# Projection phase regrouped into steps of eight row tiles, with PSUM banks, lags and waits reassigned

A Trainium2 kernel in raw Bass, reviewed for correctness before it was run.

## The reference

~~~python
import numpy as np
import jax
import jax.numpy as jnp
def _softmax(x, axis=-1):
    return jax.nn.softmax(x, axis=axis)
def _gelu(x):
    return jax.nn.gelu(x, approximate=True)
def _silu(x):
    return jax.nn.silu(x)
def _sigmoid(x):
    return jax.nn.sigmoid(x)
def _layernorm(x, axis=-1, eps=1e-05):
    m = jnp.mean(x, axis=axis, keepdims=True)
    v = jnp.var(x, axis=axis, keepdims=True)
    return (x - m) / jnp.sqrt(v + eps)
def _scatter_add(tgt, idx, src, axis=0):
    return tgt.at[idx].add(src)
def _segment_sum(src, seg, n):
    return jax.ops.segment_sum(src, seg, n)
kernel_name = 'mk_adj_preln_d1_adj_r2_0e4020'
def setup_inputs(seed: int=0):
    np.random.seed(seed)
    _w = jnp.asarray
    def _rec_inputs():
        import jax
        import jax.numpy as jnp
        _gk = jax.random.key(seed)
        x = -0.000929 + 1 * jax.random.normal(jax.random.fold_in(_gk, 1), (8192, 128), jnp.float32)
        _a = jax.random.bernoulli(jax.random.fold_in(_gk, 2), 0.000976562, (8192, 8192))
        _a = jnp.logical_or(_a, jnp.swapaxes(_a, -1, -2))
        _a = jnp.logical_or(_a, jnp.eye(8192, dtype=bool))
        _af = _a.astype(jnp.float32)
        adj = _af
        return (x, adj)
    x, adj = _rec_inputs()
    def _L0_gnn_setup():
        import jax, jax.numpy as jnp
        import numpy as np
        ALPHA = 0.2
        NEG_INF = -9000000000000000.0
        LN_EPS = 1e-05
        N = 2048
        IN_F = 128
        OUT_F = 128
        HEADS = 4
        HEAD_DIM = OUT_F // HEADS
        EDGE_PROB = 0.02
        key = jax.random.key(seed)
        kx, ka, kw, kav = jax.random.split(key, 4)
        x = jax.random.normal(kx, (N, IN_F), dtype=jnp.float32)
        adj = jax.random.bernoulli(ka, EDGE_PROB, (N, N)).astype(jnp.float32)
        adj = jnp.maximum(adj, jnp.eye(N, dtype=jnp.float32))
        def xavier(k, shape, gain=1.414):
            fan_in, fan_out = (shape[0], shape[1])
            bound = gain * np.sqrt(6.0 / (fan_in + fan_out))
            return jax.random.uniform(k, shape, jnp.float32, -bound, bound)
        W = xavier(kw, (IN_F, OUT_F))
        a = xavier(kav, (2 * HEAD_DIM, 1))
        gamma = jnp.ones((OUT_F,), dtype=jnp.float32)
        beta = jnp.zeros((OUT_F,), dtype=jnp.float32)
        return {'x': x, 'adj': adj, 'W': W, 'a': a, 'gamma': gamma, 'beta': beta}
    _L0_gnn_all = _L0_gnn_setup()
    _L0_gnn_in = {k: v for k, v in _L0_gnn_all.items() if k in ('W', 'a', 'gamma', 'beta')}
    del _L0_gnn_all
    return {'x': x, 'adj': adj, 'L0_gnn_W': _L0_gnn_in['W'], 'L0_gnn_a': _L0_gnn_in['a'], 'L0_gnn_gamma': _L0_gnn_in['gamma'], 'L0_gnn_beta': _L0_gnn_in['beta']}
def reference(x, adj, L0_gnn_W, L0_gnn_a, L0_gnn_gamma, L0_gnn_beta):
    import jax
    import jax.numpy as jnp
    def _L0_gnn_ref(x, adj, W, a, gamma, beta):
        import jax, jax.numpy as jnp
        import numpy as np
        ALPHA = 0.2
        NEG_INF = -9000000000000000.0
        LN_EPS = 1e-05
        N = 2048
        IN_F = 128
        OUT_F = 128
        HEADS = 4
        HEAD_DIM = OUT_F // HEADS
        EDGE_PROB = 0.02
        n = x.shape[0]
        head_dim = a.shape[0] // 2
        heads = W.shape[1] // head_dim
        h = (x @ W).reshape(n, heads, head_dim)
        src = jnp.einsum('nhd,d->nh', h, a[:head_dim, 0])
        dst = jnp.einsum('nhd,d->nh', h, a[head_dim:, 0])
        e = src[:, :, None] + dst.T[None, :, :]
        e = jnp.where(e > 0, e, ALPHA * e)
        mask = adj[:, None, :] > 0
        e = jnp.where(mask, e, NEG_INF)
        attn = jax.nn.softmax(e, axis=-1)
        out = jnp.einsum('nhm,mhd->nhd', attn, h)
        out = out.reshape(n, heads * head_dim)
        mu = jnp.mean(out, axis=-1, keepdims=True)
        var = jnp.var(out, axis=-1, keepdims=True)
        out = (out - mu) / jnp.sqrt(var + LN_EPS) * gamma + beta
        return out
    h = jnp.maximum(_layernorm(x, axis=-1), 0.0)
    x = x + _L0_gnn_ref(h, adj, L0_gnn_W, L0_gnn_a, L0_gnn_gamma, L0_gnn_beta)
    return x
_drawn_inputs = setup_inputs
def setup_inputs(seed=0):
    import zlib
    import numpy as np
    out = dict(_drawn_inputs(seed))
    spreads = {'L0_gnn_gamma': (1.0, 0.2), 'L0_gnn_beta': (0.0, 0.1)}
    factors = {}
    for name, (base, spread) in spreads.items():
        noise = np.random.default_rng([zlib.crc32(name.encode()), seed]).standard_normal(out[name].shape)
        drawn = base * np.exp(spread * noise) if base else spread * noise
        out[name] = jnp.asarray(drawn.astype(out[name].dtype))
    for name, factor in factors.items():
        out[name] = (out[name] * factor).astype(out[name].dtype)
    return out
~~~

## The kernel before

This version passed the check below.

Parts that the change does not touch are left out, as marked.

~~~python
import math
import concourse.bass as bass
from concourse import mybir
from contextlib import ExitStack
RMAX = bass.bass_isa.ReduceOp.max
def kernel_body(nc, x, adj, W, a, gamma, beta, out):
    fp32 = mybir.dt.float32
    bf16 = mybir.dt.bfloat16
    fp16 = mybir.dt.float16
    ALU = mybir.AluOpType
    ACT = mybir.ActivationFunctionType
    AX = mybir.AxisListType
    P = 128
    N, F = x.shape
    HD = a.shape[0] // 2
    H = W.shape[1] // HD
    HA = HD + 1
    NT = N // P
    EPS = 1e-5
    SLOPE = 0.2
    RANGE = 14.0
    H_LOW, H_HIGH = 2.0 ** -3, 2.0 ** 5
    PG = 4
    PSTEPS = NT // PG
    SG = 8
    SSTEPS = NT // SG
    IB = 4
    BI = IB * P
    BLOCKS = N // BI
    CJ = 2
    LJ = 4
    NBUF = 4
    CPL = LJ // CJ
    CHUNKS = NT // CJ
    LOADS = NT // LJ
    WC = 4 * HA
    LO = 2048.0
    SCALE = 21 * math.log(2.0)
    DEEP = 4
    STATS_AT = 8
    FLUSH_AT = 2
    ZH = H - 1
    ctx = ExitStack()
    with ctx:
        def sb(name, shape, dt):
            return ctx.enter_context(nc.sbuf_tensor(name, shape, dt))
        def sem(name):
            return ctx.enter_context(nc.semaphore(name))
        weights = sb("weights", [P, NT, H, WC], fp16)
        adj_in = sb("adj_in", [P, NBUF, IB, LJ * P], fp32)
        maskA = sb("maskA", [P, DEEP, CJ, BI], fp16)
        maskB = sb("maskB", [P, 2, H, CJ, BI], fp16)
        below = sb("below", [P, DEEP, ZH, CJ, BI], bf16)
        s_rows = sb("s_rows", [P, 2, H, BI], fp32)
        hbig = sb("hbig", [P, NT * H * HA], fp32)
        haug = hbig[:, :].rearrange("p (t h c) -> p t h c", h=H, c=HA)
        sd = sb("sd", [P, 2 * H, NT], fp32)
        negd = sb("negd", [P, NT, H], fp32)
        coefs = sb("coefs", [P, NT, H, 2], fp32)
        expU = sb("expU", [P, NT, H], fp32)
        expV = sb("expV", [P, NT, H], fp32)
        ident = sb("ident", [P, P], fp32)
        ident16 = sb("ident16", [P, P], bf16)
        ones = sb("ones", [P, P], fp32)
        zero16 = sb("zero16", [1, 512], fp16)
# ... lines 66 to 72 left out
        xin = wf[:, 0:NT * F].rearrange("p (t f) -> p t f", f=F)
        hn = wf[:, NT * F:2 * NT * F].rearrange("p (t f) -> p t f", f=F)
        place = [0]
        def take(n):
            place[0] += n
            assert place[0] <= zf.shape[1]
            return zf[:, place[0] - n:place[0]]
        hnT = take(2 * PG * P).rearrange("p (s t n) -> p s t n", s=2, n=P)
        Wsb = take(F)
        WT = take(F)
        WA = take(2 * H)
# ... lines 84 to 92 left out
        WG = 4
        WSTEPS = NT // WG
        XN = WG * H * HA
        XW = 4
# ... lines 97 to 102 left out
        LN_FLOATS = 4 * IB * F + 10 * IB
        def ln_buffers(region, at):
            def rows(k, n=1):
                return region[:, at + k * IB * F:at + (k + n) * IB * F]
            st = at + 4 * IB * F
            return {
                "feat": rows(0).rearrange("p (i f) -> p i f", f=F),
                "yout": rows(1).rearrange("p (i f) -> p i f", f=F),
                "x_res": rows(2, 2).rearrange("p (s i f) -> p s i f", s=2, f=F),
                "stats": region[:, st:st + 6 * IB].rearrange("p (i c) -> p i c", c=6),
                "mv": region[:, st + 6 * IB:st + 8 * IB].rearrange("p (i c) -> p i c", c=2),
                "lnst": region[:, st + 8 * IB:st + 10 * IB].rearrange("p (k i) -> p k i", i=IB),
            }
        e = 0
        sums = hbig[:, 0:IB * H * 2 * HA].rearrange("p (i h k c) -> p i h k c", h=H, k=2, c=HA)
        e += IB * H * 2 * HA
        lows = hbig[:, e:e + IB * H * 2 * HA].rearrange("p (i h k c) -> p i h k c", h=H, k=2, c=HA)
        e += IB * H * 2 * HA
        uu = hbig[:, e:e + IB * H * HA].rearrange("p (i h c) -> p i h c", h=H, c=HA)
        e += IB * H * HA
        vv = hbig[:, e:e + IB * H * HA].rearrange("p (i h c) -> p i h c", h=H, c=HA)
        e += IB * H * HA
        ln_fast = ln_buffers(hbig[:, :], e)
        e += LN_FLOATS
        feat, x_res = ln_fast["feat"], ln_fast["x_res"]
        e0 = hbig[:, e:e + IB * H].rearrange("p (i h) -> p i h", h=H)
        e += IB * H
        assert e <= NT * H * HA
        logits = wf[:, 0:N]
        probs = wf[:, N:2 * N]
        cap = adj_in[:, :, :, :].rearrange("p a b c -> p (a b c)")[:, 0:N]
        d_rows = s_rows[:, :, :, :].rearrange("p a b c -> p (a b c)")
        DC = N // 2
        ln_gen = ln_buffers(bf, 0)
        probsT = maskA[:, :, :, :].bitcast(fp32).rearrange("p s u i -> p s (u i)")
        TG = 4
        GROUPS = NT // TG
        neg_max = small[:, 38:39]
        denom = small[:, 39:40]
        inv_denom = small[:, 40:41]
        flag = sb("flag", [P, 1], mybir.dt.int32)
        psum = ctx.enter_context(nc.psum_tensor("psum", [P, 8, 512], fp32))
        bank = [psum[:, i] for i in range(8)]
        ptr = [bank[0], bank[1]]
        ph = [bank[2], bank[3]]
        psd = [bank[4], bank[6]]
        pmisc = bank[5]
        accA = [bank[i][:, 0:3 * WC].rearrange("p (h c) -> p h c", c=WC) for i in range(IB)]
        accB = [bank[4 + i][:, 0:2 * WC].rearrange("p (i c) -> p i c", c=WC) for i in range(IB // 2)]
        turned = [bank[6 + s][:, :].bitcast(bf16).rearrange("p (u i) -> p u i", i=BI) for s in range(2)]
        def copies(dst, z, q):
            yield (dst[:, 2 * q:2 * q + 2, 0:3].rearrange("p i h k c -> p i (h k) c"),
                   psum[:, 2 * q:2 * q + 2, 0:3 * WC].rearrange("p i (g z c) -> p i g z c", z=2, c=HA)[:, :, :, z])
            yield (dst[:, 2 * q:2 * q + 2, 3],
                   psum[:, 4 + q, 0:2 * WC].rearrange("p (i k z c) -> p i k z c", k=2, z=2, c=HA)[:, :, :, z])
        def acc(it, h):
            return accA[it][:, h, :] if h < 3 else accB[it // 2][:, it % 2, :]
        sd_dram = nc.dram_tensor("sd_scratch", [2 * H, N], fp32, kind="Internal").ap()
        w_loaded = sem("w_loaded")
        consts_loaded = sem("consts_loaded")
        a_loaded = sem("a_loaded")
        consts_made = sem("consts_made")
        asd_clear = sem("asd_clear")
        ones_made = sem("ones_made")
        wt_turned = sem("wt_turned")
        wt_copied = sem("wt_copied")
        wa_made = sem("wa_made")
        wa_copied = sem("wa_copied")
        x_loaded = [sem(f"x_loaded{i}") for i in range(SSTEPS)]
        stats_made = sem("stats_made")
        moments_made = sem("moments_made")
        norm_made = sem("norm_made")
        hn_made = sem("hn_made")
        hn_turned = sem("hn_turned")
        hnT_copied = sem("hnT_copied")
        h_made = sem("h_made")
        h_copied = sem("h_copied")
        hmax_made = sem("hmax_made")
        s_turned = sem("s_turned")
        s_copied = sem("s_copied")
        sd_stored = sem("sd_stored")
        col_max = sem("col_max")
        all_max = sem("all_max")
        bias_made = sem("bias_made")
        exps_made = sem("exps_made")
        expU_negated = sem("expU_negated")
        y_made = sem("y_made")
        coefs_made = sem("coefs_made")
# ... lines 191 to 234 left out
        def _(sp):
            x_v = x.rearrange("(t p) f -> p t f", p=P)
            sp.dma_start(Wsb, W).then_inc(w_loaded, 16)
            sp.wait_ge(asd_clear, 1)
            a_v = a.rearrange("(k d) o -> k d o", k=2)
            for h in range(H):
                for k in range(2):
                    sp.dma_start(Asd[h * HD:(h + 1) * HD, k * H + h:k * H + h + 1], a_v[k]).then_inc(a_loaded, 16)
            for g in range(1, SSTEPS):
                sp.dma_start(xin[:, g * SG:(g + 1) * SG], x_v[:, g * SG:(g + 1) * SG, :]).then_inc(x_loaded[g], 16)
# ... lines 245 to 282 left out
        def _(pool):
# ... lines 284 to 287 left out
            nc.gpsimd.memset(epsc, EPS)
            nc.gpsimd.memset(ident[:, :], 0.0).then_inc(pool_step, 1)
            pool.wait_ge(pool_step, 1)
            nc.gpsimd.affine_select(out=ident[:, :], in_=ident[:, :], compare_op=ALU.not_equal, fill=1.0,
                                    base=0, pattern=[[-1, P]], channel_multiplier=1).then_inc(pool_step, 1)
            pool.wait_ge(pool_step, 2)
            pool.sem_clear(pool_step)
            nc.gpsimd.tensor_copy(ident16[:, :], ident[:, :]).then_inc(consts_made, 1)
            nc.gpsimd.memset(mone, -1.0)
            nc.gpsimd.memset(zero16[:, :], 0.0)
            nc.gpsimd.memset(ones[:, :], 1.0)
            nc.gpsimd.memset(haug[:, :, :, HD:HA], 1.0).then_inc(ones_made, 1)
            for g in range(SSTEPS):
                ts = slice(g * SG, (g + 1) * SG)
# ... lines 302 to 330 left out
            def combine(b):
# ... lines 332 to 338 left out
                step(nc.gpsimd.tensor_tensor(uu, sums[:, :, :, 0], sums[:, :, :, 1], ALU.add))
                step(nc.gpsimd.tensor_scalar(e0, uu[:, :, :, HD], 0.0, None, ALU.is_equal))
                step(nc.gpsimd.tensor_tensor(vv, hs_b, over(e0, HA), ALU.mult))
                step(nc.gpsimd.tensor_tensor(uu, uu, vv, ALU.add))
                step(nc.gpsimd.tensor_tensor(e0, uu[:, :, :, HD], mone.rearrange("p (i h) -> p i h", h=H), ALU.pow))
                pool.sem_clear(pool_step)
                nc.gpsimd.tensor_tensor(feat.rearrange("p i (h c) -> p i h c", c=HD), uu[:, :, :, 0:HD],
                                        over(e0, HD), ALU.mult).then_inc(feat_made, 1)
            takes = fast(pool)
            with pool.If(takes > 0):
                pool.wait_ge(hsum_copied, 1)
                pool.wait_ge(coefs_made, 1)
                nc.gpsimd.memset(feat, 0.0).then_inc(feat_made, 1)
                with pool.Fori(0, BLOCKS // 2) as bp:
                    for half in range(2):
                        pool.wait_ge(x_res_loaded[half], bp * 16 + 16)
                        combine(bp * 2 + half)
                        finish(bp * 2 + half, half, ln_fast)
            with pool.Else():
                with pool.Fori(0, BLOCKS) as b:
                    pool.wait_ge(x_res_loaded[0], b * 16 + 16)
                    finish(b, 0, ln_gen)
        @block.vector
        def _(dve):
            dve.sem_inc(masks_made, DEEP)
            dve.sem_inc(maskA_made, 1)
            dve.wait_ge(wt_turned, 1)
            nc.vector.tensor_copy(WT, pmisc[:, 0:F]).then_inc(wt_copied, 1)
            dve.wait_ge(wa_made, 1)
            nc.vector.tensor_copy(WA, pmisc[:, F:F + 2 * H]).then_inc(wa_copied, 1)
            for g in range(SSTEPS):
                dve.wait_ge(x_loaded[g], 16)
                for t in range(g * SG, (g + 1) * SG):
                    last = nc.vector.bn_stats(stats[:, t], xin[:, t])
                last.then_inc(stats_made, 1)
                dve.wait_ge(stats_made, g + 1)
                for t in range(g * SG, (g + 1) * SG):
                    last = nc.vector.bn_aggr(mv[:, t], stats[:, t])
                last.then_inc(moments_made, 1)
            def max_h(st):
                dve.wait_ge(h_copied, st + 1)
                nc.vector.tensor_reduce(hmax[:, st:st + 1], haug[:, st * PG:(st + 1) * PG, :, 0:HD], axis=AX.XYZ, op=ALU.max,
                                        apply_absolute_value=True).then_inc(hmax_made, 1)
            LAG = 3
            for st in range(PSTEPS + LAG):
                if st < PSTEPS:
                    dve.wait_ge(hn_turned, st + 1)
                    if st >= 2:
                        dve.wait_ge(h_made, st - 1)
                    nc.vector.tensor_copy(hnT[:, st % 2], ptr[st % 2].rearrange("p (t n) -> p t n", n=P)).then_inc(hnT_copied, 1)
                if st >= LAG:
                    max_h(st - LAG)
            dve.wait_ge(h_copied, PSTEPS)
            dve.wait_ge(hmax_made, PSTEPS)
            nc.vector.tensor_reduce(small[:, 0:H], sd[:, H:2 * H, :], axis=AX.X, op=ALU.max).then_inc(col_max, 1)
            nc.vector.tensor_reduce(small[:, H:2 * H], sd[:, H:2 * H, :], axis=AX.X, op=ALU.min, negate=True).then_inc(col_max, 1)
            nc.vector.tensor_reduce(small[:, 2 * H:2 * H + 1], hmax, axis=AX.X, op=ALU.max).then_inc(col_max, 1)
            dve.wait_ge(s_turned, 1)
            nc.vector.tensor_copy(sd_st, pmisc[:, 0:4 * P].rearrange("p (k n) -> p k n", n=P)).then_inc(s_copied, 1)
            nc.vector.tensor_scalar(negd[:, :, :].rearrange("p t h -> p h t"), sd[:, H:2 * H, :], -1.0, None, ALU.mult)
            dve.wait_ge(all_max, 1)
            nc.vector.tensor_scalar(small[:, 56:60], small[:, 16:16 + H], -1.0, SCALE, ALU.mult, ALU.add)
            nc.vector.tensor_scalar(small[:, 60:64], small[:, 16:16 + H], -SLOPE, SCALE, ALU.mult, ALU.add).then_inc(bias_made, 1)
            for h in range(H):
                nc.vector.tensor_scalar(yv[:, 0, h], sd[:, h, :], small[:, 16 + h:17 + h], 0.0, ALU.add, ALU.min)
                last = nc.vector.tensor_scalar(yv[:, 1, h], sd[:, h, :], small[:, 16 + h:17 + h], 0.0, ALU.add, ALU.max)
            last.then_inc(y_made, 1)
            step = chain_on(dve, dve_step)
            nc.vector.tensor_scalar(small[:, 36:37], small[:, 24:25], H_HIGH, None, ALU.is_le)
            nc.vector.tensor_scalar(small[:, 37:38], small[:, 24:25], H_LOW, None, ALU.is_ge)
            step(nc.vector.tensor_tensor(small[:, 32:36], small[:, 16:16 + H], small[:, 16 + H:16 + 2 * H], ALU.add))
            step(nc.vector.tensor_scalar(small[:, 32:36], small[:, 32:36], RANGE, None, ALU.is_le))
            step(nc.vector.tensor_reduce(small[:, 41:42], small[:, 32:38], axis=AX.X, op=ALU.min))
            nc.vector.tensor_copy(flag[:, :], small[:, 41:42]).then_inc(flag_made, 1)
            dve.sem_clear(dve_step)
            def row_stats(buf):
                for i in range(IB):
                    last = nc.vector.bn_stats(buf["stats"][:, i], buf["feat"][:, i])
                last.then_inc(feat_stats, 1)
            def row_moments(buf):
                dve.wait_ge(feat_stats, 1)
                dve.sem_clear(feat_stats)
                for i in range(IB):
                    last = nc.vector.bn_aggr(buf["mv"][:, i], buf["stats"][:, i])
                last.then_inc(feat_moments, 1)
            def general():
                dve.wait_ge(coefs_made, 1)
                dve.wait_ge(sd_stored, 16)
                dve.sem_inc(gen_d_used, 1)
                dve.sem_inc(gen_feat, 1)
                dve.sem_inc(feat_moments, 1)
                BIG = 9e15
                with dve.Fori(0, BLOCKS) as b:
                    with dve.Fori(0, IB) as i:
# ... lines 433 to 439 left out
                        with dve.Fori(0, H) as h:
                            m = t * H + h
                            step = chain_on(dve, dve_step)
                            for c in range(2):
                                part = logits[:, c * DC:(c + 1) * DC]
                                dve.wait_ge(gen_d, m * 32 + (c + 1) * 16)
                                nc.vector.tensor_scalar(part, d_rows, sd[:, bass.ds(h, 1), bass.ds(t, 1)].squeeze(2), None,
                                                        ALU.add).then_inc(gen_d_used, 1)
                                dve.wait_ge(gen_d_used, m * 2 + (c + 2))
                                step(nc.vector.scalar_tensor_tensor(part, part, SLOPE, part, ALU.mult, ALU.max))
                                step(nc.vector.tensor_tensor(part, part, cap[:, c * DC:(c + 1) * DC], ALU.min))
                            nc.vector.tensor_reduce(neg_max, logits, axis=AX.X, op=ALU.max, negate=True).then_inc(gen_logits, 1)
                            dve.sem_clear(dve_step)
                            for g in range(GROUPS):
                                dve.wait_ge(gen_turned, m * GROUPS + (g + 1))
                                if g >= 2:
                                    dve.wait_ge(gen_multiplied, m * GROUPS + (g - 1))
                                nc.vector.tensor_copy(probsT[:, g % 2], bank[6 + g % 2][:, :]).then_inc(gen_copied, 1)
                            dve.wait_ge(gen_summed, m + 1)
                            step = chain_on(dve, dve_step)
                            step(nc.vector.reciprocal(inv_denom, denom))
                            dve.sem_clear(dve_step)
                            nc.vector.tensor_scalar(ln_gen["feat"][:, bass.ds(i, 1), bass.ds(h * HD, HD)].squeeze(1), bank[0][:, 0:HD],
                                                    inv_denom, None, ALU.mult).then_inc(gen_feat, 1)
                    dve.wait_ge(gen_feat, b * (IB * H) + (IB * H + 1))
# ... lines 465 to 467 left out
            with dve.If(takes > 0):
# ... lines 469 to 471 left out
                with dve.Fori(0, WSTEPS // 2) as g2:
                    for q in range(2):
                        g = g2 * 2 + q
                        for k, ex in enumerate((expU, expV)):
                            nc.vector.tensor_tensor(xw[2 * q + k], haug[:, bass.ds(g * WG, WG)],
                                                    ex[:, bass.ds(g * WG, WG), :].unsqueeze(3).broadcast_to([P, WG, H, HA]),
                                                    ALU.mult).then_inc(scaled, 1)
# ... lines 479 to 490 left out
                def edges(c, k):
                    dve.wait_ge(tile_turned, c + (2 * NBUF + 1))
                    dve.wait_ge(masks_used, c + 1)
                    nc.vector.tensor_scalar(maskA[:, k % DEEP], turned[k % 2], 0.0, 1.0, ALU.is_le, ALU.subtract).then_inc(maskA_made, 1)
                def masks(c, k, half, next_edges=True):
                    dve.wait_ge(masks_used, c + (DEEP - 1))
                    dve.wait_ge(maskA_made, c + 2)
# ... lines 498 to 500 left out
                                                       maskA[:, k % DEEP, u], ALU.is_lt, ALU.logical_and)
                    if next_edges:
                        edges(c + 1, k + 1)
                    dve.wait_ge(below_made, c + 1)
                    nc.vector.tensor_tensor(maskB[:, k % 2, H - ZH:H].rearrange("p h u i -> p h (u i)"),
                                            below[:, k % DEEP].rearrange("p h u i -> p h (u i)"),
                                            maskA[:, k % DEEP].rearrange("p u i -> p (u i)").unsqueeze(1).broadcast_to([P, ZH, CJ * BI]),
                                            ALU.logical_and).then_inc(masks_made, 1)
                def flush(b):
                    dve.wait_ge(masks_used, b * CHUNKS + DEEP)
                    dve.wait_ge(acc_read, b + 1)
                    for dst, src in copies(sums, 0, 1):
                        nc.vector.tensor_copy(dst, src)
                    for dst, src in copies(lows, 1, 1):
                        last = nc.vector.tensor_scalar(dst, src, 1.0 / LO, None, ALU.mult)
                    last.then_inc(acc_copied, 1)
                def attend(b, half, loads, last=False):
                    dve.wait_ge(rows_loaded[half], loads)
                    for k in range(CHUNKS):
                        masks(b * CHUNKS + k, k, half, next_edges=not (last and k == CHUNKS - 1))
                        if k == 0:
                            flush(b)
                        if k == STATS_AT:
                            dve.wait_ge(feat_made, b + 1)
                            row_stats(ln_fast)
                        if k == STATS_AT + 1:
                            row_moments(ln_fast)
                edges(0, 0)
                with dve.Fori(0, BLOCKS // 2 - 1) as bp:
                    for half in range(2):
                        attend(bp * 2 + half, half, bp * 16 + 16)
                for half in range(2):
                    attend(BLOCKS - 2 + half, half, 8 * BLOCKS, last=half == 1)
                flush(BLOCKS)
                dve.wait_ge(feat_made, BLOCKS + 1)
                row_stats(ln_fast)
                row_moments(ln_fast)
            with dve.Else():
                general()
        @block.scalar
        def _(act):
            act.dma_start(xin[:, 0:SG], x.rearrange("(t p) f -> p t f", p=P)[:, 0:SG, :]).then_inc(x_loaded[0], 16)
            LAG = 3
            for st in range(PSTEPS + LAG):
                if st < PSTEPS:
                    act.wait_ge(norm_made, st * PG // SG + 1)
                    for t in range(st * PG, (st + 1) * PG):
                        last = nc.scalar.activation(hn[:, t], xin[:, t], ACT.Relu, bias=nmr[:, t:t + 1], scale=rstd[:, t:t + 1])
                    last.then_inc(hn_made, 1)
                if st >= LAG:
                    t0 = (st - LAG) * PG
                    act.wait_ge(h_made, st - LAG + 1)
                    nc.scalar.activation(haug[:, t0:t0 + PG, :, 0:HD],
                                         ph[(st - LAG) % 2].rearrange("p (t h c) -> p t h c", h=H, c=HD), ACT.Copy)
                    nc.scalar.activation(sd[:, :, t0:t0 + PG], psd[(st - LAG) % 2][:, 0:PG * 2 * H].rearrange("p (t c) -> p c t", c=2 * H),
                                         ACT.Copy).then_inc(h_copied, 1)
            act.wait_ge(bias_made, 1)
            for h in range(H):
                nc.scalar.activation(expU[:, :, h], sd[:, H + h, :], ACT.Exp, bias=small[:, 56 + h:57 + h])
                last = nc.scalar.activation(expV[:, :, h], sd[:, H + h, :], ACT.Exp, bias=small[:, 60 + h:61 + h], scale=SLOPE)
            last.then_inc(exps_made, 1)
            act.wait_ge(y_made, 1)
            nc.scalar.activation(coefs[:, :, :, 0].rearrange("p t h -> p h t"), yv[:, 0], ACT.Exp, scale=1.0 - SLOPE)
            nc.scalar.activation(coefs[:, :, :, 1].rearrange("p t h -> p h t"), yv[:, 1], ACT.Exp, scale=SLOPE - 1.0).then_inc(coefs_made, 1)
            def general():
                with act.Fori(0, NT * H) as m:
                    act.wait_ge(gen_logits, m + 1)
                    nc.scalar.activation(probs, logits, ACT.Exp, bias=neg_max, accum_out=denom).then_inc(gen_probs, 1)
            takes = fast(act)
            with act.If(takes > 0):
                with act.Fori(0, WSTEPS // 2) as g2:
                    for q in range(2):
                        for k in range(2):
                            act.wait_ge(scaled, g2 * 4 + (2 * q + k + 1))
                            nc.scalar.activation(weights[:, bass.ds((g2 * 2 + q) * WG, WG), :, 2 * k * HA:(2 * k + 1) * HA],
                                                 xw[2 * q + k], ACT.Copy, scale=1.0 / LO).then_inc(hi_made, 1)
                def flush(b):
                    act.wait_ge(masks_used, b * CHUNKS + DEEP)
                    act.wait_ge(acc_read, b + 1)
                    for dst, src in copies(sums, 0, 0):
                        nc.scalar.activation(dst, src, ACT.Copy)
                    for dst, src in copies(lows, 1, 0):
                        last = nc.scalar.activation(dst, src, ACT.Copy, scale=1.0 / LO)
                    last.then_inc(acc_copied, 1)
                def compare(c, k, half):
                    act.wait_ge(masks_made, c + 1)
                    for u in range(CJ):
                        for z in range(ZH):
                            h = H - ZH + z
                            last = nc.scalar.activation(below[:, k % DEEP, z, u], s_rows[:, half, h], ACT.Relu,
                                                        bias=negd[:, k * CJ + u:k * CJ + u + 1, h], scale=-1.0)
                    last.then_inc(below_made, 1)
                with act.Fori(0, BLOCKS // 2) as bp:
                    for half in range(2):
                        b = bp * 2 + half
                        act.wait_ge(rows_loaded[half], bp * 16 + 16)
                        for k in range(CHUNKS):
                            compare(b * CHUNKS + k, k, half)
                            if k == FLUSH_AT:
                                if half == 0:
                                    act.wait_ge(hsum_copied, 1)
                                flush(b)
                flush(BLOCKS)
            with act.Else():
                general()
        @block.tensor
        def _(pe):
            pe.sem_inc(tile_turned, 2 * NBUF)
            pe.wait_ge(consts_made, 1)
            pe.wait_ge(w_loaded, 16)
            nc.tensor.transpose(pmisc[:, 0:F], Wsb, ident[:, :]).then_inc(wt_turned, 1)
            pe.wait_ge(wt_copied, 1)
            pe.wait_ge(a_loaded, 16 * 2 * H)
            nc.tensor.matmul(pmisc[:, F:F + 2 * H], WT, Asd, start=True, stop=True).then_inc(wa_made, 1)
            pe.wait_ge(wa_copied, 1)
            def turn_rows(st):
                pe.wait_ge(hn_made, st + 1)
                if st >= 2:
                    pe.wait_ge(hnT_copied, st - 1)
                for t in range(PG):
                    last = nc.tensor.transpose(ptr[st % 2][:, t * P:(t + 1) * P], hn[:, st * PG + t], ident[:, :])
                last.then_inc(hn_turned, 1)
            turn_rows(0)
            for st in range(PSTEPS):
                if st + 1 < PSTEPS:
                    turn_rows(st + 1)
                pe.wait_ge(hnT_copied, st + 1)
                if st >= 2:
                    pe.wait_ge(h_copied, st - 1)
                for t in range(PG):
                    nc.tensor.matmul(ph[st % 2][:, t * F:(t + 1) * F], hnT[:, st % 2, t], Wsb, start=True, stop=True)
                    last = nc.tensor.matmul(psd[st % 2][:, t * 2 * H:(t + 1) * 2 * H], hnT[:, st % 2, t], WA, start=True, stop=True)
                last.then_inc(h_made, 1)
            pe.wait_ge(h_copied, PSTEPS)
            for k in range(4):
                last = nc.tensor.transpose(pmisc[:, k * P:(k + 1) * P], sd[:, 2 * k:2 * k + 2, :].rearrange("p h t -> p (h t)"), ident[:, :])
            last.then_inc(s_turned, 1)
            def general():
                with pe.Fori(0, BLOCKS * IB) as t:
                    with pe.Fori(0, H) as h:
                        m = t * H + h
                        pe.wait_ge(gen_probs, m + 1)
                        def turn_probs(g):
                            if g >= 2:
                                pe.wait_ge(gen_copied, m * GROUPS + (g - 1))
                            for u in range(TG):
                                j = (g * TG + u) * P
                                last = nc.tensor.transpose(bank[6 + g % 2][:, u * P:(u + 1) * P], probs[:, j:j + P], ident[:, :])
                            last.then_inc(gen_turned, 1)
                        turn_probs(0)
                        for g in range(GROUPS):
                            if g + 1 < GROUPS:
                                turn_probs(g + 1)
                            pe.wait_ge(gen_copied, m * GROUPS + (g + 1))
                            for u in range(TG):
                                last = nc.tensor.matmul(bank[0][:, 0:HD], probsT[:, g % 2, u * P:(u + 1) * P],
                                                        haug[:, g * TG + u, bass.ds(h, 1), 0:HD].squeeze(1),
                                                        start=g + u == 0, stop=g * TG + u == NT - 1)
                            last.then_inc(gen_multiplied, 1)
                        pe.drain().then_inc(gen_summed, 1)
            takes = fast(pe)
            with pe.If(takes > 0):
                pe.wait_ge(s_copied, 1)
                pe.wait_ge(ones_made, 1)
                for t in range(NT):
                    last = nc.tensor.matmul(pmisc[:, 0:H * HA], ones[:, :], hbig[:, t * H * HA:(t + 1) * H * HA],
                                            start=t == 0, stop=t == NT - 1)
                last.then_inc(hsum_made, 1)
                pe.wait_ge(hsum_copied, 1)
                def turn(slot, k, cc):
                    a16 = adj_in[:, k].bitcast(bf16)
                    for u in range(CJ):
                        for it in range(IB):
                            j0 = 2 * (cc * CJ + u) * P
                            last = nc.tensor.transpose(turned[slot][:, u, it * P:(it + 1) * P],
                                                       a16[:, it, j0 + 1:j0 + 2 * P:2], ident16[:, :])
                    last.then_inc(tile_turned, 1)
                def clear():
                    for i in range(IB + IB // 2):
                        used = (3 if i < IB else 2) * WC
                        last = nc.tensor.matmul(bank[i][:, 0:used], zero16[0:1, 0:P], zero16[0:1, 0:used], start=True, stop=False,
                                                skip_group_check=True)
                    return last
                def products(c, k):
                    pe.wait_ge(masks_made, c + (DEEP + 1))
                    for u in range(CJ):
                        w = weights[:, k * CJ + u]
                        for it in range(IB):
                            cols = slice(it * P, (it + 1) * P)
                            mA = maskA[:, k % DEEP, u, cols]
                            nc.tensor.matmul(accA[it][:, :, 0:2 * HA], mA, w[:, 0:3, 0:2 * HA], start=False, stop=False,
                                             skip_group_check=True)
                            nc.tensor.matmul(accB[it // 2][:, it % 2, 0:2 * HA], mA, w[:, 3, 0:2 * HA], start=False, stop=False,
                                             skip_group_check=True)
                            for h in range(H):
                                last = nc.tensor.matmul(acc(it, h), maskB[:, k % 2, h, u, cols], w[:, h], start=False, stop=False,
                                                        skip_group_check=True)
                    last.then_inc(masks_used, 1)
                def attend(b, last=False):
                    for k in range(CHUNKS):
                        ahead = k + 2
                        load, part = divmod(ahead, CPL)
                        if not (last and ahead >= CHUNKS):
                            if part == 0:
                                pe.wait_ge(adj_loaded[load % NBUF], b * (16 * LOADS // NBUF) + 16 * (load // NBUF + 1))
                            pe.wait_ge(maskA_made, b * CHUNKS + (k + 2))
                            turn(ahead % 2, load % NBUF, part)
                        if k == 0:
                            pe.wait_ge(acc_copied, b * 2 + 2)
                            clear()
                        products(b * CHUNKS + k, k)
                clear().then_inc(masks_used, DEEP)
                pe.wait_ge(adj_loaded[0], 16)
                turn(0, 0, 0)
                turn(1, 0, 1)
                with pe.Fori(0, BLOCKS - 1) as b:
                    attend(b)
                attend(BLOCKS - 1, last=True)
            with pe.Else():
                general()
_INS = ["x", "adj", "L0_gnn_W", "L0_gnn_a", "L0_gnn_gamma", "L0_gnn_beta"]
def kernel(**inputs):
# ... lines 723 to 728 left out
    for name in _INS:
        arr = _np.ascontiguousarray(inputs[name])
        arrays[f"in_{name}_dram"] = arr
        args.append(nc.dram_tensor(f"in_{name}_dram", arr.shape, _mybir.dt.from_np(arr.dtype), kind="ExternalInput").ap())
    o = nc.dram_tensor("out_0_dram", arrays["in_x_dram"].shape, _mybir.dt.float32, kind="ExternalOutput").ap()
# ... lines 734 to 737 left out
~~~

## The change

The opening phase normalises x, transposes it on the tensor engine, projects it with W and WA, and copies the result into `haug` and `sd`. The change doubles the rows per step from four tiles to eight, so PE, ACT and DVE exchange half as many semaphore increments. Transposed rows are double-buffered over two pairs of banks (0/1 and 6/7). The projection keeps one pair (2/3) and one bank for the attention scores (4), reused on every step. The lag of the copies shrinks from three steps to two to match.

~~~diff
--- before.py
+++ after.py
@@ -19,9 +19,9 @@
     EPS = 1e-5
     SLOPE = 0.2
     RANGE = 14.0
     H_LOW, H_HIGH = 2.0 ** -3, 2.0 ** 5
-    PG = 4
+    PG = 8
     PSTEPS = NT // PG
     SG = 8
     SSTEPS = NT // SG
     IB = 4
@@ -142,11 +142,11 @@
         inv_denom = small[:, 40:41]
         flag = sb("flag", [P, 1], mybir.dt.int32)
         psum = ctx.enter_context(nc.psum_tensor("psum", [P, 8, 512], fp32))
         bank = [psum[:, i] for i in range(8)]
-        ptr = [bank[0], bank[1]]
+        ptr = [[bank[0], bank[1]], [bank[6], bank[7]]]
         ph = [bank[2], bank[3]]
-        psd = [bank[4], bank[6]]
+        psd = bank[4]
         pmisc = bank[5]
         accA = [bank[i][:, 0:3 * WC].rearrange("p (h c) -> p h c", c=WC) for i in range(IB)]
         accB = [bank[4 + i][:, 0:2 * WC].rearrange("p (i c) -> p i c", c=WC) for i in range(IB // 2)]
         turned = [bank[6 + s][:, :].bitcast(bf16).rearrange("p (u i) -> p u i", i=BI) for s in range(2)]
@@ -378,15 +378,18 @@
             def max_h(st):
                 dve.wait_ge(h_copied, st + 1)
                 nc.vector.tensor_reduce(hmax[:, st:st + 1], haug[:, st * PG:(st + 1) * PG, :, 0:HD], axis=AX.XYZ, op=ALU.max,
                                         apply_absolute_value=True).then_inc(hmax_made, 1)
-            LAG = 3
+            LAG = 2
             for st in range(PSTEPS + LAG):
                 if st < PSTEPS:
                     dve.wait_ge(hn_turned, st + 1)
                     if st >= 2:
                         dve.wait_ge(h_made, st - 1)
-                    nc.vector.tensor_copy(hnT[:, st % 2], ptr[st % 2].rearrange("p (t n) -> p t n", n=P)).then_inc(hnT_copied, 1)
+                    for i in range(2):
+                        last = nc.vector.tensor_copy(hnT[:, st % 2, 4 * i:4 * i + 4],
+                                                     ptr[st % 2][i][:, :].rearrange("p (t n) -> p t n", n=P))
+                    last.then_inc(hnT_copied, 1)
                 if st >= LAG:
                     max_h(st - LAG)
             dve.wait_ge(h_copied, PSTEPS)
             dve.wait_ge(hmax_made, PSTEPS)
@@ -539,9 +542,9 @@
                 general()
         @block.scalar
         def _(act):
             act.dma_start(xin[:, 0:SG], x.rearrange("(t p) f -> p t f", p=P)[:, 0:SG, :]).then_inc(x_loaded[0], 16)
-            LAG = 3
+            LAG = 2
             for st in range(PSTEPS + LAG):
                 if st < PSTEPS:
                     act.wait_ge(norm_made, st * PG // SG + 1)
                     for t in range(st * PG, (st + 1) * PG):
@@ -549,11 +552,12 @@
                     last.then_inc(hn_made, 1)
                 if st >= LAG:
                     t0 = (st - LAG) * PG
                     act.wait_ge(h_made, st - LAG + 1)
-                    nc.scalar.activation(haug[:, t0:t0 + PG, :, 0:HD],
-                                         ph[(st - LAG) % 2].rearrange("p (t h c) -> p t h c", h=H, c=HD), ACT.Copy)
-                    nc.scalar.activation(sd[:, :, t0:t0 + PG], psd[(st - LAG) % 2][:, 0:PG * 2 * H].rearrange("p (t c) -> p c t", c=2 * H),
+                    for i in range(2):
+                        nc.scalar.activation(haug[:, t0 + 4 * i:t0 + 4 * i + 4, :, 0:HD],
+                                             ph[i][:, :].rearrange("p (t h c) -> p t h c", h=H, c=HD), ACT.Copy)
+                    nc.scalar.activation(sd[:, :, t0:t0 + PG], psd[:, 0:PG * 2 * H].rearrange("p (t c) -> p c t", c=2 * H),
                                          ACT.Copy).then_inc(h_copied, 1)
             act.wait_ge(bias_made, 1)
             for h in range(H):
                 nc.scalar.activation(expU[:, :, h], sd[:, H + h, :], ACT.Exp, bias=small[:, 56 + h:57 + h])
@@ -617,20 +621,20 @@
                 pe.wait_ge(hn_made, st + 1)
                 if st >= 2:
                     pe.wait_ge(hnT_copied, st - 1)
                 for t in range(PG):
-                    last = nc.tensor.transpose(ptr[st % 2][:, t * P:(t + 1) * P], hn[:, st * PG + t], ident[:, :])
+                    last = nc.tensor.transpose(ptr[st % 2][t // 4][:, (t % 4) * P:(t % 4 + 1) * P], hn[:, st * PG + t], ident[:, :])
                 last.then_inc(hn_turned, 1)
             turn_rows(0)
             for st in range(PSTEPS):
                 if st + 1 < PSTEPS:
                     turn_rows(st + 1)
                 pe.wait_ge(hnT_copied, st + 1)
-                if st >= 2:
-                    pe.wait_ge(h_copied, st - 1)
+                if st >= 1:
+                    pe.wait_ge(h_copied, st)
                 for t in range(PG):
-                    nc.tensor.matmul(ph[st % 2][:, t * F:(t + 1) * F], hnT[:, st % 2, t], Wsb, start=True, stop=True)
-                    last = nc.tensor.matmul(psd[st % 2][:, t * 2 * H:(t + 1) * 2 * H], hnT[:, st % 2, t], WA, start=True, stop=True)
+                    nc.tensor.matmul(ph[t // 4][:, (t % 4) * F:(t % 4 + 1) * F], hnT[:, st % 2, t], Wsb, start=True, stop=True)
+                    last = nc.tensor.matmul(psd[:, t * 2 * H:(t + 1) * 2 * H], hnT[:, st % 2, t], WA, start=True, stop=True)
                 last.then_inc(h_made, 1)
             pe.wait_ge(h_copied, PSTEPS)
             for k in range(4):
                 last = nc.tensor.transpose(pmisc[:, k * P:(k + 1) * P], sd[:, 2 * k:2 * k + 2, :].rearrange("p h t -> p (h t)"), ident[:, :])
~~~

## The check

The check is the build for the chip, then a run in the instruction-level simulator with its race detector on. The run must end, and the outputs must be finite and agree with the reference within bounds. The ways it can end:

A. it passes
B. a data race: two accesses to the same memory (SBUF, PSUM or DRAM) that nothing orders, a PSUM bank conflict among them
C. a semaphore race: a wait that different increments can meet, or an increment or clear that is not ordered with a wait and can change what the wait sees
D. deadlock or hang: instructions wait on each other for ever, whether the build finds the cycle, the simulator stops, or the run times out
E. NaN or inf turns up in an output or on the way
F. wrong values: finite, but they differ from the reference by more than the check allows
G. a read of memory that was never written or still holds another tile's data, or an access out of bounds
H. the build refuses the kernel: no space, an operand or instruction that the hardware rules do not allow, or a check of the builder such as low-precision accumulation
I. the chip stops the program with an error

## The review, before the run

With NT = 64, `PG = 8` gives `PSTEPS = 8`. SG is also 8, so `act.wait_ge(norm_made, st * PG // SG + 1)` becomes st + 1, which is exactly the group holding this step's eight tiles.

**Single-buffered ph and psd (banks 2, 3, 4).** PE writes them and ACT reads them.
- PE step st now waits `pe.wait_ge(h_copied, st)` from st = 1, so ACT has finished step st − 1 before the banks are overwritten.
- ACT waits `h_made, st - LAG + 1`, raised by the last matmul of the step. `h_copied` rides on the last of ACT's three in-order copies.
- The old st − 1 wait would have been a race here, but it was updated.

**ptr (banks 0/1 and 6/7).** PE writes them and DVE reads them.
- `turn_rows(st)` waits `hnT_copied, st - 1`, which means DVE has copied step st − 2, the previous user of that pair.
- `hnT_copied` sits on the second of the two DVE copies.
- Bank 6 was the old `psd[1]`, and that use is gone. `turned` takes banks 6 and 7 only after PE has waited for `hnT_copied` 8. `clear()` on banks 0–5 comes after `h_copied` 8.

**hnT.** DVE rewrites slot st % 2 after `h_made, st - 1`, so PE has finished step st − 2. PE reads it after `hnT_copied, st + 1`.

**Deadlock with LAG = 2.**
- ACT at st = 2 posts `hn_made` 3, then waits for `h_made` 1. PE step 0 needs `hn_made` 2 for its look-ahead and `hnT_copied` 1, both available.
- ACT at st = 3 waits for `h_made` 2. PE step 1 needs `hn_made` 3, `hnT_copied` 2 and `h_copied` 1, all posted earlier.
- In general ACT at st needs `h_made` st − 1. PE step st − 2 needs `hn_made` st, already posted before that wait, and `h_copied` st − 2 from ACT's previous trip.
- DVE posts its copy before `max_h(st - 2)`, so PE is never starved by the reduction. `max_h(st - 2)` needs `h_copied` st − 1, which ACT produces in trip st.
- In the drain, ACT trips 8 and 9 take steps 6 and 7, and PE's last wait in its loop is `h_copied` 7. No cycle.

**Counts.** `hn_made`, `hn_turned`, `hnT_copied`, `h_made`, `h_copied` and `hmax_made` each reach 8, and the visible final waits use `PSTEPS`. Each has one incrementing engine.

**Shapes.**
- Each half of ph and ptr is 4 × 128 = 512 fp32 columns, one bank.
- psd uses 8 × 8 = 64 columns.
- Offsets `4 * i`, `t // 4` and `t % 4` agree on both sides.
- All these matmuls are `start=True, stop=True` on separate columns. The Trainium skill's PSUM page says a starting matmul clears written bits, not data, so neighbouring columns keep their results.

**Least trusted place: the scratch arena.** `take(2 * PG * P)` grows from 1024 to 2048 floats under `assert place[0] <= zf.shape[1]`, and the definition of `zf` is not shown.
- Visible or inferable takes are 2048 + 128 + 128 + 8 (`WA`), then about 8 (`Asd`), 384 (`stats`), 128 (`mv`), 64 + 64 + 64 (`rstd`, `nmr`, `vpe`). That is about 3024.
- If `zf` views `below`, it holds 6144 floats. If it views `maskB`, it holds 4096. Both fit.
- The other buffers move up by 1024 floats. If the arena is `below`, they land in mask slots that ACT overwrites no earlier than before, after `bias_made`, `y_made` and `rows_loaded`.
- `hmax` is used as a bare access pattern, so it is most likely sized by `PSTEPS`. A fixed 16 columns would leave eight unwritten, and the last maximum would be a read of memory that was never written.

Numerics are unchanged: the same products and copies run, and the maximum is only grouped differently.

Chances: A 91, B 2, C 1, D 1, E 1, F 1, G 1, H 2, I 0.

Forecast: A

## The result

The version passed the check.

## Which parts matter

Each of these was run through the same check:

- the change without its part at lines 23 to 23 (from `PG = 4`) of the kernel before: was refused by the build ("IndexError: slice (Some(4), Some(8), None) for dimension 2 is out of range [0, 4] for [128, 2, 4, 128] /   line 738, in kernel: kernel_body(nc, *args, o) /   line 361, in kernel_body: @block.vector")

## Why

The new step is eight tiles and every consumer was moved with it. With NT = 64, `PG = 8` gives eight steps. The passing run is the main evidence, and the waits show why it holds.

**Projection banks 2, 3 and 4.** This is the riskiest place, because the old pair of step buffers is now one buffer. PE writes `ph` and `psd` on every step, and ACT copies them out.
- The write is held by `pe.wait_ge(h_copied, st)` from st = 1, so step st − 1 has been copied before step st starts.
- The read is held by `act.wait_ge(h_made, st - LAG + 1)`. `h_copied` is raised by the `sd` copy, after both `haug` copies in ACT's queue.
- Had the old `if st >= 2` with `st - 1` stayed, PE could have written banks that ACT was still reading. That slip was not run.

**Transposed rows.** `ptr` alternates banks 0/1 with banks 6/7.
- `pe.wait_ge(hnT_copied, st - 1)` means that step st − 2, the last user of the pair, has been copied.
- `hnT_copied` is on the second of two DVE copies. Raised by the first, it would have left the second bank of the pair and half of `hnT` uncovered (not run).
- Bank 6 was free because `psd` became `bank[4]` alone. `turned` reuses banks 6 and 7 only after PE has passed `hnT_copied` 8 and `h_copied` 8.

**hnT slots.** DVE waits for `h_made` st − 1 before it refills slot st % 2. PE has then finished step st − 2.

**The wait cycle.** In trip st, ACT posts `hn_made` st + 1 first and only then waits for `h_made` st − 1, which is PE's step st − 2. That step needs `hn_made` st from its look-ahead, `hnT_copied` st − 1, and `h_copied` st − 2. ACT posted the first of these in its trip st − 1 and the third by the end of that trip. DVE posts the second in its own trip st − 2, ahead of the `max_h` of that trip. Nothing points back. A lag of 0 would have closed a cycle: ACT would wait for step st while PE's `turn_rows(st + 1)` waited for ACT's next trip (not run).

**Shapes.** Half a step is 4 × 128 = 512 fp32 columns, one bank. `t // 4` and `t % 4` on PE match `4 * i` on DVE and ACT. `psd` takes 64 columns.

**The run with a part left out.** With `PG = 4` kept, the build refused the DVE copy: "slice (Some(4), Some(8), None) for dimension 2 is out of range [0, 4] for [128, 2, 4, 128]". The literal 4s and the pairs of banks assume eight tiles, while `hnT` is sized from `PG`. So this part belongs to the rest of the change. The message says nothing about the waits.

**Not settled.** No run weakens the new `h_copied` wait, restores either `LAG`, or moves the increment between the two copies. By the code, a lag of 3 also looks free of a cycle, so the `LAG` edits may not be needed for correctness. The definitions of `zf`, `hmax` and the normalising code on GpSimd are left out. The pass shows that the grown `take(2 * PG * P)` met its assert, but not by how much. No timing is shown.

## On a chip

The Trainium skill's PSUM page says that two engines in the same bank and quadrant at once raise an error on the chip. In this phase the printed waits keep PE away from banks 0–4, 6 and 7 while ACT or DVE reads them, and ACT (2, 3, 4) and DVE (0, 1, 6, 7) read different banks, so the printed code gives no reason to expect that. No chip run is shown, and any speed gain is open.

## The review in hindsight

The forecast of A was right. The deciding step was the check of banks 2, 3 and 4: the review saw that `ph` and `psd` had lost their second buffer, then checked that the wait had moved from "The old st − 1 wait" to `pe.wait_ge(h_copied, st)`. It also followed ACT, PE and DVE through general trip numbers with the new lag and found every needed increment posted earlier.

It named the scratch arena as the least trusted place. That was reasonable, since `take(2 * PG * P)` is the one allocation seen to grow and `zf` is not printed. Its total of about 3024 floats, and the candidates `below` and `maskB`, remain inference. The pass shows only that the assert held. The same goes for `hmax`: a finite, correct output fits a width of `PSTEPS` but does not prove it.

One small gap: it checked that offsets agree under `PG = 8` but did not say that the new literals 4 and `range(2)` work only for that value. The run with `PG = 4` shows that coupling. It did not bear on the forecast.

## What to carry to other kernels

When a step grows and a double buffer becomes a single one, check that the producer's wait moved one step closer to the consumer, and that each increment sits on the last of the split copies. Replay the loop with the new lag and confirm that each engine posts what the others need before it blocks. Look for literals that now encode the step size: here the DVE copy with its literal 4s was refused by the build when `PG` stayed at 4.
